# A change to a kernel

A Trainium2 kernel in raw Bass. Each change is traced through the code before it is run; then its result is given, and at the end why.

## The inputs

From the reference program:

~~~python
kernel_name = 'mk_sandwich_d1_jaxref_r8_ecb6a4'
~~~

The reference program's inputs, by name, type and shape:

~~~text
L0_attn_x: float32 [16, 256, 256]
L0_attn_in_proj_w: float32 [1288, 256]
L0_attn_conv_w: float32 [768, 4]
L0_attn_conv_b: float32 [768]
L0_attn_dt_bias: float32 [8]
L0_attn_A_log: float32 [8]
L0_attn_D: float32 [8]
L0_attn_norm_w: float32 [512]
L0_attn_out_proj_w: float32 [256, 512]
L0_ffn_gate_w: float32 [64, 256]
L0_ffn_w_gate: float32 [64, 176, 256]
L0_ffn_w_up: float32 [64, 176, 256]
L0_ffn_w_down: float32 [64, 256, 176]
L0_ffn_sh_gate: float32 [352, 256]
L0_ffn_sh_up: float32 [352, 256]
L0_ffn_sh_down: float32 [256, 352]
~~~

## The kernel

This version passes the check below. Parts that the changes do not touch are left out, as marked.

~~~python
from contextlib import ExitStack
import numpy as np
import concourse.bass as bass
from concourse import mybir
FP32 = mybir.dt.float32
BF16 = mybir.dt.bfloat16
I32 = mybir.dt.int32
U32 = mybir.dt.uint32
ALU = mybir.AluOpType
ACT = mybir.ActivationFunctionType
AX = mybir.AxisListType
P = 128
NB, SEQ, DM = 16, 256, 256
NT = NB * SEQ
TPB = SEQ // P
KD = DM // P
DI, DS, NH, HD, KW = 512, 128, 8, 64, 4
CD = DI + 2 * DS
CT = CD // P
XT = DI // P
CB, CC = XT, XT + 1
DIN = 2 * DI + 2 * DS + NH
# ... lines 23 to 31 stand in the diff
FT = (FS + P - 1) // P
F2 = FS - (FT - 1) * P
NSLOT = NE * CAP
NQ = NE * CAPT // P
SKIP = 1 << 20
EPS = 1e-5
LOW = -1e30
PER = dict(
    tensor=dict(a_xT_ps=1, a_xbc_ps=CT // 2, a_z_ps=TPB, a_dt_ps=1,
                b_small_ps=1, b_cum_ps=TPB, b_xs_ps=TPB, b_st_ps=1, b_yd_ps=TPB, b_yo_ps=1,
                d_yT_ps=TPB, d_out_ps=1, c_hT_ps=1, c_lg_ps=1, p_pos_ps=1,
                e_T_ps=KD, e_G_ps=3, e_tail=1, e_D_ps=2, s_U_ps=3, s_D_ps=1),
# ... lines 44 to 46 left out
    vector=dict(n_stats=5, n_norm=TPB, a_conv=(KW - 1) * CT, a_dtx=1, a_dt=2,
                b_small=4, b_xdt=3, b_m1=1, b_y=4, d_ms=1, d_ao=7, d_aon=TPB, d_h=5, d_hn=TPB,
                c_top=9, p_slot=17, e_xTv=1, e_hid=2, e_eov=1, s_hid=2, s_acc=20),
    gpsimd=dict(n_rstd=1, b_m0=1, b_skip=TPB, b_yg=TPB, d_rms=1, d_rs=1, d_x1=TPB, d_hrs=1,
                e_gidx=1, e_sidx=1, s_rs=1, s_out=TPB),
# ... lines 52 to 54 left out
def build(nc, T):
    ctx = ExitStack()
    with ctx:
        def sb(name, shape, dt=FP32, stack=ctx):
            return stack.enter_context(nc.sbuf_tensor(name, shape, dt))
        def sem(name):
            return ctx.enter_context(nc.semaphore(name))
        def pair(name):
            return [sem(name + "0"), sem(name + "1")]
        S = {name: sem(name) for name in ROUND}
        ld_x0, ld_x1, ld_w, ld_small, ld_c = (sem("ld_" + n) for n in "x0 x1 w small c".split())
        st_table, st_h, ld_table = sem("st_table"), pair("st_h"), sem("ld_table")
        sc_table, ld_gu, ld_dn, ga_x, sc_y, ld_y, st_out = (
            pair(n) for n in "sc_table ld_gu ld_dn ga_x sc_y ld_y st_out".split())
        const_pool, const_dve, const_act = sem("const_pool"), sem("const_dve"), sem("const_act")
# ... lines 70 to 77 stand in the diff
        ident = sb("ident", [P, P])
        ones = sb("ones", [P, P])
        neghalf = sb("neghalf", [P, TPB])
        zero_row = sb("zero_row", [P, DM])
        wsu = sb("wsu", [P, KD, 2 * FS])
        wsd = sb("wsd", [P, FT, DM])
        cnt_i = sb("cnt_i", [P, NE + 1], I32)
        we = [sb(f"we{i}", [P, KD * GW + DM]) for i in range(2)]
        we1 = [sb(f"we1{i}", [P, DM]) for i in range(2)]
        tok_idx = sb("tok_idx", [P, NE * CAPT], I32)
        row_idx = sb("row_idx", [P, NE * CAPT], I32)
# ... lines 89 to 98 left out
        win = sa("win", [P, KD, DIN])
        wo = sa("wo", [P, XT, DM])
        wg = sa("wg", [P, KD, NE])
# ... lines 102 to 113 left out
        xT = sa("xT", [P, KD, SEQ])
# ... lines 115 to 124 left out
        M = sa("M", [P, TPB, NH, P])
        xs, xdt, skip, yg, yT = (sa(n, [P, TPB, DI]) for n in "xs xdt skip yg yT".split())
        xw, state, yoff, junk = (sa(n, [P, DI]) for n in "xw state yoff junk".split())
        wleft, ecum = sa("wleft", [P, NH]), sa("ecum", [P, NH])
        ss, ms, rms = (sa(n, [P, TPB]) for n in "ss ms rms".split())
        ao, aon, h = (sa(n, [P, TPB, DM]) for n in "ao aon h".split())
        b_stt, b_mv, b_ve, b_rst = sa("b_stt", [P, TPB, 6]), sa("b_mv", [P, TPB, 2]), sa("b_ve", [P, TPB]), sa("b_rst", [P, TPB])
        h_st, h_mv, h_ve, h_rst = sa("h_st", [P, TPB, 6]), sa("h_mv", [P, TPB, 2]), sa("h_ve", [P, TPB]), sa("h_rst", [P, TPB])
        hTb = sa("hTb", [P, KD, SEQ])
# ... lines 134 to 136 left out
        nmx, esum, rsum, s6, s6e, r6 = (sa(n, [P, TPB]) for n in "nmx esum rsum s6 s6e r6".split())
        e64 = sa("e64", [P, TPB, NE])
        ixf, e6, pk, slot, over, fits, p6, w6 = (
            sa(n, [P, TPB, TOPK]) for n in "ixf e6 pk slot over fits p6 w6".split())
        oh = sa("oh", [P, TPB, TOPK, NE])
        sel = sa("sel", [P, TPB, TOPK, NE])
        chosen = sa("chosen", [P, TPB, NE], BF16)
        slot_i = [sa(f"slot_i{i}", [P, TPB * TOPK], I32) for i in range(2)]
        pa.close()
        pb = ExitStack()
# ... lines 147 to 162 stand in the diff
        cacc, cn = sbb("cacc", [P, TPB, DM]), sbb("cn", [P, TPB, DM])
        c_st, c_mv, c_ve, c_rs = sbb("c_st", [P, TPB, 6]), sbb("c_mv", [P, TPB, 2]), sbb("c_ve", [P, TPB]), sbb("c_rs", [P, TPB])
        fin = [sbb(f"fin{i}", [P, TPB, DM]) for i in range(2)]
        pb.close()
        bank = [ctx.enter_context(nc.psum_tensor(f"bank{i}", [P, 512], FP32)) for i in range(8)]
        h_dram = nc.dram_tensor("h_rows", [NT, DM], FP32, kind="Internal").ap()
        table = nc.dram_tensor("slot_table", [NSLOT, 2], FP32, kind="Internal").ap()
        y_rows = nc.dram_tensor("y_rows", [NT * TOPK, DM], FP32, kind="Internal").ap()
        def start(eng, which):
            for name, k in PER[which].items():
                eng.sem_inc(S[name], CREDIT * k)
        def hold(eng):
            if eng is nc.gpsimd:
                eng.sem_inc(tick_pool, 1)
            elif eng is nc.sync:
                eng.sem_inc(tick_sp, 1)
        def hold_dve(i):
            if not isinstance(i, int):
                nc.vector.sem_inc(tick_dve, 1)
        def wait(eng, s, value):
            if isinstance(value, int) and value == 0:
                return
            eng.wait_ge(s, value)
            if not isinstance(value, int):
                hold(eng)
        def need(eng, name, i, n=None):
            if isinstance(i, int):
                if i < 0:
                    return
                if name[0] in "nabdcp":
                    i = min(i, NB - 1)
            k = ROUND[name]
            wait(eng, S[name], i * k + ((k if n is None else n) + CREDIT * k))
        def pipeline(eng, items, lags, work, peel=0):
            lo = max(lags) + max(lags) % 2 + peel
            hi = items + min(lags)
            hi -= (hi - lo) % 2
            def at(m, par, n=None):
                out = []
                for lag in lags:
                    q = par - lag
                    on = n is None or 0 <= n - lag < items
                    out.append((m * 2 + q, m + q // 2, q % 2) if on else None)
                return out
            for n in range(min(lags), lo):
                work(*at(n // 2, n % 2, n))
            with eng.Fori(lo // 2, hi // 2) as m:
                for par in range(2):
# ... lines 211 to 216 stand in the diff
                eng.wait_ge(sc_table[q], NB // 2 * TPB * TOPK * 16)
                eng.wait_ge(st_h[q], (NB // 2 + 1) * 16)
        block = ctx.enter_context(nc.Block())
        @block.sync
        def _(sp):
            for q in range(2):
                sp.sem_inc(st_h[q], 16)
            sp.dma_start(x_all[:, 0:TPB * DM].rearrange("p (t d) -> p t d", d=DM),
# ... lines 225 to 231 left out
            sp.dma_start(x_all[:, TPB * DM:].rearrange("p (t d) -> p t d", d=DM),
# ... lines 233 to 236 left out
            sp.dma_start(table.rearrange("(p s) c -> p s c", p=P), table0[:]).then_inc(st_table, 16)
            def load_gate_up(e, m, par):
                need(sp, "e_G_ps", e - 2)
                need(sp, "e_tail", e - 2)
                sp.dma_start(we[par][:, 0:KD * GW], T["we"][bass.ts(e, P), 0:KD * GW]).then_inc(ld_gu[par], 16)
            def load_down(e, m, par):
                need(sp, "e_D_ps", e - 2)
                need(sp, "e_tail", e - 2)
                sp.dma_start(we[par][:, KD * GW:], T["we"][bass.ts(e, P), KD * GW:]).then_inc(ld_dn[par], 16)
                sp.dma_start(we1[par][0:F1, :], T["we1"][bass.ts(e, F1), :]).then_inc(ld_dn[par], 16)
# ... lines 247 to 256 left out
            sp.dma_start(tab[:], table.rearrange("(q g s) c -> g q s c", g=P, s=P)).then_inc(ld_table, 16)
            most = sp.value_load(cnt_i[0:1, NE:NE + 1])
            with sp.If(most > CAP):
                sp.dma_start(y_rows.rearrange("(p r) d -> p r d", p=P),
                             zero_row[:, None, :].to_broadcast([P, NT * TOPK // P, DM])).then_inc(y_zero, 16)
                sp.wait_ge(y_zero, 16)
                sp.sem_inc(tick_sp, 1)
            sp.sem_inc(y_ready, 1)
# ... lines 265 to 267 left out
            with sp.Fori(2, NE // 2) as m:
                for par in range(2):
                    load_gate_up(m * 2 + par, m, par)
                    load_down(m * 2 + par - 1, m - 1 + par, 1 - par)
            load_down(NE - 1, NE // 2 - 1, 1)
            def load_y(b, m, par):
                need(sp, "s_acc", b - 2, 12)
                sp.dma_start(yb[par][:], y_rows[bass.ts(b, SEQ * TOPK), :].rearrange(
                    "(t p k) d -> p t k d", p=P, k=TOPK)).then_inc(ld_y[par], 16)
            def store_out(b, m, par):
                need(sp, "s_out", b)
                sp.dma_start(T["out"][bass.ts(b, SEQ), :].rearrange("(t p) d -> p t d", p=P), fin[par][:]
                             ).then_inc(st_out[par], 16)
            for q in range(2):
# ... lines 282 to 287 stand in the diff
                for par in range(2):
                    store_out(m * 2 + par - 2, m - 1, par)
                    load_y(m * 2 + par, m, par)
            for b in range(NB - 2, NB):
                store_out(b, b // 2, b % 2)
            for q in range(2):
                sp.wait_ge(st_out[q], (NB // 2 + 1) * 16)
        @block.gpsimd
        def _(pool):
            start(pool, "gpsimd")
            for q in range(2):
                pool.sem_inc(st_out[q], 16)
            pool.memset(table0[:, :, 0:1], 0.0)
            pool.memset(table0[:, :, 1:2], float(SKIP)).then_inc(const_pool, 1)
            pool.memset(we1[0][:], 0.0)
            pool.memset(we1[1][:], 0.0).then_inc(const_pool, 1)
# ... lines 304 to 308 left out
            pool.memset(step_pay[:, :, 1:2], float(SEQ * TOPK))
# ... lines 310 to 338 left out
            def rows(n, b, d, f):
# ... lines 340 to 358 left out
                if b:
                    need(pool, "b_y", b[0] - 1)
                    for t in range(TPB):
                        need(pool, "b_xs", b[0], t + 1)
                        pool.tensor_tensor(skip[:, t], xs[:, t], Dx[:].rearrange("p h d -> p (h d)"), ALU.mult
                                           ).then_inc(S["b_skip"], 1)
                if d:
                    need(pool, "d_ao", d[0])
                    pool.tensor_tensor(b_rst[:], b_ve[:], neghalf[:], ALU.pow).then_inc(S["d_rs"], 1)
                    for t in range(TPB):
                        need(pool, "d_aon", d[0], t + 1)
                        xrow = x_all[:, bass.ts(d[0] * TPB + t, DM)]
# ... lines 371 to 375 left out
                if b:
                    for t in range(TPB):
                        need(pool, "b_y", b[0], 1 if t == 0 else 4)
                        pool.tensor_tensor(yg[:, t], yg[:, t], zs[b[2]][:, t], ALU.mult).then_inc(S["b_yg"], 1)
            pipeline(pool, NB, [0, 2, 3, 6], rows)
            phase_a_over(pool)
            for i in range(2):
                pool.memset(hid[i][:], 0.0)
# ... lines 384 to 441 stand in the diff
                    need(pool, "s_acc", b[0], 18)
                    pool.tensor_tensor(c_rs[:], c_ve[:], neghalf[:], ALU.pow).then_inc(S["s_rs"], 1)
                    wait(pool, st_out[b[2]], (b[1] + 1) * 16)
                    for t in range(TPB):
                        need(pool, "s_acc", b[0], 19 + t)
                        pool.tensor_tensor(fin[b[2]][:, t], cn[:, t], x_all[:, bass.ts(b[0] * TPB + t, DM)],
                                           ALU.add).then_inc(S["s_out"], 1)
            pipeline(pool, NB, [1], finish)
        @block.tensor
        def _(pe):
            start(pe, "tensor")
            def mm(out, lhsT, rhs, first=True, last=True):
                return nc.tensor.matmul(out, lhsT, rhs, start=first, stop=last)
            def rotate(out, in_):
                return nc.tensor.transpose(out, in_, ident[:])
# ... lines 457 to 460 left out
            def transposed(out, src):
                for k in range(KD):
                    for t in range(TPB):
                        last = rotate(out[:, k * SEQ + t * P:k * SEQ + (t + 1) * P], src[:, t, bass.ts(k, P)])
                return last
            def cumulate(b, t, banks):
                for half in range(2):
                    out = bank[banks[half]]
                    mm(out[:], ident16[:], mask4[:], True, False)
                    for hh in range(NH // 2):
                        at = half * (NH // 2) + hh
                        last = mm(out[:, bass.ts(hh, P)], dA[b[2]][:, t, at:at + 1].to_broadcast([P, P]), tri[:],
                                  False, hh == NH // 2 - 1)
                last.then_inc(S["b_cum_ps"], 1)
            def project(a, k0, out):
                for k in range(k0, k0 + 2):
                    for dd in range(KD):
                        last = mm(out[:, bass.ts(k % 2, SEQ)], win[:, dd, DI + k * P:DI + (k + 1) * P],
                                  xT[:, dd, :], dd == 0, dd == KD - 1)
                last.then_inc(S["a_xbc_ps"], 1)
            def within(b, t, out):
                for hh in range(NH):
                    last = mm(out[:, bass.ts(hh, HD)], M[:, t, hh, :], xdt[:, t, bass.ts(hh, HD)])
                last.then_inc(S["b_yd_ps"], 1)
            def mamba(a, b, d, c, p):
# ... lines 486 to 489 left out
                if b:
                    B = xbc[b[2]]
# ... lines 492 to 499 left out
                    rotate(bank[4][:, 384:512], B[:, CB, 0:P]).then_inc(S["b_small_ps"], 1)
                if p:
# ... lines 502 to 504 left out
                    for t in range(TPB):
# ... lines 506 to 509 left out
                        last = mm(out, ones16[:], cnt16[:], False, True)
                    last.then_inc(S["p_pos_ps"], 1)
# ... lines 512 to 515 left out
                if d:
                    need(pe, "b_exp", d[0])
                    need(pe, "a_z", d[0] + 1)
                    for t in range(TPB):
                        need(pe, "b_yg", d[0], t + 1)
                        for k in range(XT):
                            last = rotate(bank[3 * t][:, bass.ts(k, P)], yg[:, t, bass.ts(k, P)])
                        last.then_inc(S["d_yT_ps"], 1)
# ... lines 524 to 532 left out
                if d:
                    for t in range(TPB):
                        need(pe, "d_yT", d[0], t + 1)
                        for k in range(XT):
                            last = mm(bank[0][:, bass.ts(t, DM)], yT[:, t, bass.ts(k, P)], wo[:, k, :],
                                      k == 0, k == XT - 1)
                    last.then_inc(S["d_out_ps"], 1)
                if b:
                    need(pe, "a_xT", b[0] + 1)
                    need(pe, "d_yT", b[0] - 1)
                    for t in range(TPB):
                        for k in range(XT):
                            last = rotate(bank[2 + t][:, bass.ts(k, P)], B[:, k, bass.ts(t, P)])
                        last.then_inc(S["b_xs_ps"], 1)
                if a:
# ... lines 548 to 552 left out
                    for t in range(TPB):
                        for dd in range(KD):
                            last = mm(bank[4][:, bass.ts(t, NH)], xT[:, dd, bass.ts(t, P)],
                                      win[:, dd, DI + CD:DIN], dd == 0, dd == KD - 1)
                    last.then_inc(S["a_dt_ps"], 1)
                if c:
                    need(pe, "c_hT", c[0])
                    need(pe, "b_small", c[0] + 2)
                    for t in range(TPB):
                        for dd in range(KD):
                            last = mm(bank[4][:, P + t * NE:P + (t + 1) * NE], hTb[:, dd, bass.ts(t, P)], wg[:, dd, :],
                                      dd == 0, dd == KD - 1)
                    last.then_inc(S["c_lg_ps"], 1)
# ... lines 566 to 569 left out
                if a:
                    need(pe, "b_xs", a[0] - 1)
                    for t in range(TPB):
                        for dd in range(KD):
                            last = mm(bank[2 + t][:], xT[:, dd, bass.ts(t, P)], win[:, dd, 0:DI],
                                      dd == 0, dd == KD - 1)
                        last.then_inc(S["a_z_ps"], 1)
                if b:
# ... lines 578 to 580 left out
                    mm(bank[6][:], BT[:], xw[:]).then_inc(S["b_st_ps"], 1)
# ... lines 582 to 586 left out
                    mm(bank[7][:], B[:, CC, P:2 * P], state[:]).then_inc(S["b_yo_ps"], 1)
                    need(pe, "b_m1", b[0])
                    within(b, 1, bank[6])
            pipeline(pe, NB, [1, 2, 3, 4, 5], mamba)
            need(pe, "p_slot", NB - 1)
            mm(bank[0][:, 0:NE], ones16[:], cnt16[:]).then_inc(cnt_ps, 1)
            phase_a_over(pe)
            pe.wait_ge(ld_table, 16)
            for q in range(NQ):
                for f in range(2):
# ... lines 597 to 658 stand in the diff
            need(pe, "e_hid", NE - 1)
            pe.wait_ge(ld_c, 32)
            def shared(u, d):
                if u:
                    o = 3 * u[2]
                    need(pe, "s_hid", u[0] - 2)
                    cols = bass.ts(u[0], SEQ)
                    for k, parts in enumerate((((0, P), (P, P)), ((FS, P), (FS + P, P)),
                                               ((2 * P, F2), (FS + 2 * P, F2)))):
                        for i, (at, n) in enumerate(parts):
                            for dd in range(KD):
                                last = mm(bank[o + k][0:n, bass.ts(i, SEQ)], wsu[:, dd, at:at + n],
                                          hT_all[:, dd, cols], dd == 0, dd == KD - 1)
                        last.then_inc(S["s_U_ps"], 1)
                if d:
                    need(pe, "s_hid", d[0])
                    need(pe, "s_acc", d[0] - 2, 3)
                    for t in range(TPB):
                        for f in range(FT):
                            n = P if f < FT - 1 else F2
                            last = mm(bank[6 + d[2]][:, bass.ts(t, DM)], s_hd[0:n, f, bass.ts(t, P)],
                                      wsd[0:n, f, :], f == 0, f == FT - 1)
                    last.then_inc(S["s_D_ps"], 1)
            pipeline(pe, NB, [0, 1], shared)
        @block.scalar
        def _(act):
# ... lines 685 to 699 left out
            def mamba(a, b, d, c, p):
# ... lines 701 to 710 left out
                if a:
                    need(act, "a_xT_ps", a[0])
                    need(act, "a_z_ps", a[0] - 1)
                    f(xT[:].rearrange("p k s -> p (k s)"), bank[2][:], ACT.Copy).then_inc(S["a_xT"], 1)
                if p:
                    need(act, "c_top", p[0], 7)
                    need(act, "p_slot", p[0] - 1)
                    for t in range(TPB):
                        f(e64[:, t], lg[:, t], ACT.Exp, bias=nmx[:, t:t + 1], accum_out=esum[:, t:t + 1]
                          ).then_inc(S["p_exp"], 1)
                        f(e6[:, t], mx[:, t, 0:TOPK], ACT.Exp, bias=nmx[:, t:t + 1]).then_inc(S["p_exp"], 1)
# ... lines 722 to 729 left out
                if d:
                    need(act, "d_out_ps", d[0] - 1)
                    for t in range(TPB):
                        need(act, "d_yT_ps", d[0], t + 1)
                        f(yT[:, t], bank[3 * t][:], ACT.Copy).then_inc(S["d_yT"], 1)
                if c:
                    need(act, "c_hT_ps", c[0])
                    need(act, "c_lg_ps", c[0] - 1)
                    f(hTb[:].rearrange("p k s -> p (k s)"), bank[5][:], ACT.Copy).then_inc(S["c_hT"], 1)
# ... lines 739 to 743 left out
                if b:
                    need(act, "b_skip", b[0] - 1)
                    need(act, "b_xdt", b[0] - 1)
                    for t in range(TPB):
                        need(act, "b_xs_ps", b[0], t + 1)
                        f(xs[:, t], bank[2 + t][:], ACT.Copy).then_inc(S["b_xs"], 1)
# ... lines 750 to 754 left out
                if a:
# ... lines 756 to 764 left out
                    for t in range(TPB):
                        need(act, "a_z_ps", a[0], t + 1)
                        f(zs[a[2]][:, t], bank[2 + t][:], ACT.Silu).then_inc(S["a_z"], 1)
                if b:
                    need(act, "b_st_ps", b[0])
                    need(act, "b_yo_ps", b[0] - 1)
                    f(state[:], bank[6][:], ACT.Copy).then_inc(S["b_st"], 1)
                if a:
                    need(act, "a_conv", a[0])
                    need(act, "b_yo_ps", a[0] - 2)
# ... lines 775 to 812 stand in the diff
                    o = 3 * u[2]
                    need(act, "s_hid", u[0] - 1)
                    need(act, "s_U_ps", u[0], 1)
                    f(s_sg[:, 0:2, :].rearrange("p k s -> p (k s)"), bank[o][:], ACT.Silu).then_inc(S["s_silu"], 1)
                    need(act, "s_U_ps", u[0])
                    f(s_sg[0:F2, 2, :], bank[o + 2][0:F2, 0:SEQ], ACT.Silu).then_inc(S["s_silu"], 1)
            pipeline(act, NB, [0], shared)
        @block.vector
        def _(dve):
# ... lines 822 to 826 left out
            v.tensor_scalar(negA[:], expA[:], -1.0, None, ALU.mult).then_inc(const_dve, 1)
            v.tensor_copy(Dx[:], hpar[:, 2, :][:, :, None].to_broadcast([P, NH, HD])).then_inc(const_dve, 1)
            for k in range(XT):
                v.tensor_scalar(wo[:, k, :], wo[:, k, :], normw[:, k:k + 1], None, ALU.mult).then_inc(const_dve, 1)
# ... lines 831 to 834 left out
            def moments(name, n, src, st, mv, ve):
                item, base = name
                hold_dve(base)
                for t in range(TPB):
                    v.bn_stats(out=st[:, t, :], in_=src(t)).then_inc(S[item], 1)
# ... lines 840 to 850 left out
            def taps(a, k0, out):
                need(dve, "a_conv0", a[0], k0 + 2)
                for s in range(1, KW):
                    for k in range(k0, k0 + 2):
                        if s > 1:
                            need(dve, "a_conv", a[0], k0 * (KW - 1) + (s - 2) * 2 + k % 2 + 1)
                        v.scalar_tensor_tensor(
                            out=acc[:, k, s:], in0=out[:, k % 2 * SEQ:(k % 2 + 1) * SEQ - s],
                            scalar=convp[:, k, KW - 1 - s:KW - s], in1=acc[:, k, s:],
                            op0=ALU.mult, op1=ALU.add).then_inc(S["a_conv"], 1)
            def mamba(n, a, b, d, c, p):
# ... lines 862 to 879 left out
                if d:
                    need(dve, "d_ss", d[0])
                    need(dve, "d_rms", d[0] - 1)
                    v.tensor_scalar(ms[:], ss[:], 1.0 / DI, EPS, ALU.mult, ALU.add).then_inc(S["d_ms"], 1)
                if n:
                    need(dve, "n_rstd", n[0])
                    need(dve, "a_xT_ps", n[0] - 1)
                    for t in range(TPB):
                        v.tensor_scalar(xn[:, t], x_all[:, bass.ts(n[0] * TPB + t, DM)], a_mv[:, t, 0:1],
                                        a_rs[:, t:t + 1], ALU.subtract, ALU.mult).then_inc(S["n_norm"], 1)
# ... lines 890 to 911 left out
                if d:
                    need(dve, "d_rs", d[0])
                    for t in range(TPB):
                        v.tensor_scalar(aon[:, t], ao[:, t], b_mv[:, t, 0:1], b_rst[:, t:t + 1],
                                        ALU.subtract, ALU.mult).then_inc(S["d_aon"], 1)
# ... lines 917 to 923 left out
                if d:
                    need(dve, "d_hrs", d[0])
                    need(dve, "c_hT_ps", d[0] - 1)
                    wait(dve, st_h[1 - d[2]], (d[1] + (1 if d[2] == 0 else 2)) * 16)
                    for t in range(TPB):
                        v.tensor_scalar(h[:, t], x_all[:, bass.ts(d[0] * TPB + t, DM)], h_mv[:, t, 0:1],
                                        h_rst[:, t:t + 1], ALU.subtract, ALU.mult).then_inc(S["d_hn"], 1)
# ... lines 931 to 944 left out
                if c:
# ... lines 946 to 955 left out
                    v.tensor_scalar(nmx[:], mx[:, :, 0], -1.0, None, ALU.mult).then_inc(S["c_top"], 1)
                    need(dve, "c_top", c[0], 5)
                    v.tensor_copy(ixf[:], ix[:, :, 0:TOPK]).then_inc(S["c_top"], 1)
# ... lines 959 to 961 left out
                if a:
# ... lines 963 to 968 left out
                    v.tensor_tensor(dA[a[2]][:], dt[a[2]][:], negA[:, None, :].to_broadcast([P, TPB, NH]),
                                    ALU.mult).then_inc(S["a_dt"], 1)
# ... lines 971 to 990 left out
            def places(p):
                def nth(i):
                    need(dve, "p_slot", p[0], i)
                def done(ins):
# ... lines 995 to 1014 left out
                done(v.tensor_reduce(out=s6[:], in_=p6[:], axis=AX.X, op=ALU.add))
                wait(dve, sc_table[p[2]], p[1] * (TPB * TOPK * 16))
                done(v.tensor_tensor(slot_i[p[2]][:].rearrange("p (t k) -> p t k", t=TPB), slot[:], over[:],
                                     ALU.add))
                nth(11)
                done(v.tensor_scalar(s6e[:], s6[:], 1e-20, None, ALU.add))
                done(v.tensor_tensor(pay[p[2]][:], pay[1 - p[2]][:], step_pay[:], ALU.add))
                nth(13)
                done(v.reciprocal(r6[:], s6e[:]))
                nth(15)
                done(v.tensor_tensor(w6[:], p6[:], bc(r6[:], TOPK), ALU.mult))
                nth(16)
                done(v.tensor_tensor(w_all[:, bass.ts(p[0], TPB * TOPK)].rearrange("p (t k) -> p t k", t=TPB),
                                     w6[:], fits[:], ALU.mult))
            pipeline(dve, NB, [0, 1, 2, 3, 4, 5], mamba, peel=2)
            dve.wait_ge(cnt_ps, 1)
            v.tensor_copy(cnt_i[:, 0:NE], bank[0][:, 0:NE]).then_inc(cnt_sb, 1)
            v.tensor_reduce(out=cnt[:, 0:1], in_=bank[0][:, 0:NE], axis=AX.X, op=ALU.max).then_inc(cnt_sb, 1)
            dve.wait_ge(cnt_sb, 2)
            v.tensor_copy(cnt_i[:, NE:NE + 1], cnt[:, 0:1]).then_inc(cnt_sb, 1)
            phase_a_over(dve)
            dve.wait_ge(tab_ps, 2 * NQ)
            for q in range(NQ):
# ... lines 1038 to 1045 stand in the diff
                    need(dve, "e_G_ps", t[0] - 2)
                    v.tensor_copy(xgT[t[2]][:, 1, :], bank[1][:]).then_inc(S["e_xTv"], 1)
                if g:
                    need(dve, "e_D_ps", g[0] - 2)
                    need(dve, "e_G_ps", g[0])
                    need(dve, "e_silu", g[0], 1)
                    v.tensor_tensor(hid[g[2]][:, 0, :], sg[g[2]][:, 0, :], bank[3][:], ALU.mult
                                    ).then_inc(S["e_hid"], 1)
# ... lines 1054 to 1077 stand in the diff
                    need(dve, "s_D_ps", u[0] - 1)
                    need(dve, "s_U_ps", u[0])
                    need(dve, "s_silu", u[0])
                    v.tensor_tensor(s_hd[:, 0:2, :].rearrange("p k s -> p (k s)"),
                                    s_sg[:, 0:2, :].rearrange("p k s -> p (k s)"), bank[o + 1][:], ALU.mult
                                    ).then_inc(S["s_hid"], 1)
                    v.tensor_tensor(s_hd[0:F2, 2, :], s_sg[0:F2, 2, :], bank[o + 2][0:F2, SEQ:2 * SEQ], ALU.mult
                                    ).then_inc(S["s_hid"], 1)
                if d:
                    def nth(n):
                        need(dve, "s_acc", d[0], n)
                    def done(ins):
                        ins.then_inc(S["s_acc"], 1)
                    need(dve, "s_acc", d[0] - 1)
                    done(v.tensor_copy(wb[:].rearrange("p t k -> p (t k)"),
                                       w_all[:, bass.ts(d[0], TPB * TOPK)]))
                    nth(1)
                    wait(dve, ld_y[d[2]], (d[1] + 1) * 16)
                    need(dve, "s_D_ps", d[0])
                    for k in range(TOPK):
                        for t in range(TPB):
                            if k:
                                nth(2 * k + t)
                            prev = cacc[:, t] if k else bank[6 + d[2]][:, bass.ts(t, DM)]
# ... lines 1102 to 1112 left out
def kernel(**inputs):
# ... lines 1114 to 1125 left out
    arrays = dict(
# ... lines 1127 to 1135 left out
        we=np.ascontiguousarray(np.concatenate([gu, down_t[:, 0:P, :]], axis=2).reshape(NE * P, -1)),
        we1=np.ascontiguousarray(down_t[:, P:, :].reshape(NE * F1, DM)),
# ... lines 1138 to 1145 left out
~~~

## The check

Each version is built for the chip and then run in the instruction-level simulator with its race detector on. The run must end, and the outputs must be finite and agree with the reference within bounds. A version can fail by a data race, a semaphore race, a deadlock, NaN or inf, wrong values, a read of memory that it has not written, or a refusal by the build. The simulator fills memory that was never written with NaN and refuses most reads of bytes that still belong to an earlier tile. The race detector takes semaphore waits and drains, with what follows from them, as order. Queue order serves between TensorE's matmuls and transposes, except in the row-tile case below; on another engine it does not order a compute instruction's write after an earlier compute instruction's read, whatever the distance. It also counts as data races, when nothing orders them, two engines on one PSUM bank and 32-partition quadrant, reads included; two matmuls from different row tiles of one tiling mode into one bank and quadrant; and two Pool instructions in which different Q7 cores both read or both write the same 16 partitions, the cores being counted from each operand's start partition. A wait on an engine's compute instruction covers its earlier compute instructions. Most reads of SBUF or PSUM bytes last written under another tensor's name are refused, padding included.

## Change 1, to the kernel above

~~~diff
--- before.py
+++ after.py
@@ -23,9 +23,10 @@
 NE, TOPK, FE, FS = 64, 6, 176, 352
 CAP = 2 * ((NT * TOPK + NE - 1) // NE)
 CAPT = CAP // P
-MAIN = 4
-MR = MAIN * P
-EXTRA = CAPT - MAIN
+MAIN = 3
+WIDE = MAIN + 1
+WR = WIDE * P
+TAIL = CAPT - WIDE
 F1 = FE - P
 UO = 64
 GW = 2 * P + UO + F1
@@ -70,8 +71,9 @@
         tick_sp, tick_pool, tick_dve = sem("tick_sp"), sem("tick_pool"), sem("tick_dve")
         cnt_ps, cnt_sb, tab_ps, tab_sb = sem("cnt_ps"), sem("cnt_sb"), sem("tab_ps"), sem("tab_sb")
         y_zero, y_ready = sem("y_zero"), sem("y_ready")
-        t_idx, t_ga, t_T_ps, t_xT, t_G_ps, t_silu, t_hid, t_D_ps, t_eo, t_sc = (
-            sem("t_" + n) for n in "idx ga T_ps xT G_ps silu hid D_ps eo sc".split())
+        ga_w, sc_w, w_idx = pair("ga_w"), pair("sc_w"), sem("w_idx")
+        t_idx, t_ga, t_T_ps, t_xT, t_G_ps, t_silu, t_hid, t_D_ps, t_eo, t_sc, t_free = (
+            sem("t_" + n) for n in "idx ga T_ps xT G_ps silu hid D_ps eo sc free".split())
         x_all = sb("x_all", [P, NT // P * DM])
         hT_all = sb("hT_all", [P, KD, NT])
         w_all = sb("w_all", [P, NT // P * TOPK])
@@ -147,16 +149,17 @@
         def sbb(name, shape, dt=FP32):
             return sb(name, shape, dt, pb)
         tab = sbb("tab", [P, NQ, P, 2])
-        xg = [sbb(f"xg{i}", [P, MAIN, DM]) for i in range(2)]
-        xgT = [sbb(f"xgT{i}", [P, KD, MR]) for i in range(2)]
-        g_idx = [sbb(f"g_idx{i}", [P, MAIN], I32) for i in range(2)]
-        s_idx = [sbb(f"s_idx{i}", [P, MAIN], I32) for i in range(2)]
-        sg = [sbb(f"sg{i}", [P, 2, MR]) for i in range(2)]
-        hid = [sbb(f"hid{i}", [P, 2, MR]) for i in range(2)]
-        eo = [sbb(f"eo{i}", [P, MAIN, DM]) for i in range(2)]
-        t_xg, t_out = sbb("t_xg", [P, DM]), sbb("t_out", [P, DM])
-        t_xgT, t_sg, t_hd = (sbb(n, [P, 2, P]) for n in "t_xgT t_sg t_hd".split())
-        t_i = sbb("t_i", [P, 2], I32)
+        xg = [sbb(f"xg{i}", [P, WIDE, DM]) for i in range(2)]
+        xgT = [sbb(f"xgT{i}", [P, KD, WR]) for i in range(2)]
+        g_idx = [sbb(f"g_idx{i}", [P, WIDE], I32) for i in range(2)]
+        s_idx = [sbb(f"s_idx{i}", [P, WIDE], I32) for i in range(2)]
+        sg = [sbb(f"sg{i}", [P, 2, WR]) for i in range(2)]
+        hid = [sbb(f"hid{i}", [P, 2, WR]) for i in range(2)]
+        eo = [sbb(f"eo{i}", [P, WIDE, DM]) for i in range(2)]
+        t_xg, t_out = (sbb(n, [P, TAIL, DM]) for n in "t_xg t_out".split())
+        t_xgT, t_sg, t_hd = (sbb(n, [P, 2, TAIL * P]) for n in "t_xgT t_sg t_hd".split())
+        t_gi, t_si = sbb("t_gi", [P, TAIL], I32), sbb("t_si", [P, TAIL], I32)
+        dummy = [sbb(f"dummy{i}", [P, 2]) for i in range(2)]
         s_sg, s_hd = sbb("s_sg", [P, FT, SEQ]), sbb("s_hd", [P, FT, SEQ])
         yb = [sbb(f"yb{i}", [P, TPB, TOPK, DM]) for i in range(2)]
         wb = sbb("wb", [P, TPB, TOPK])
@@ -211,6 +214,13 @@
                     work(*at(m, par))
             for n in range(hi, items + max(lags)):
                 work(*at(n // 2, n % 2, n))
+        def count_of(eng, e):
+            return eng.value_load(cnt_i[0:1, bass.ds(e, 1)])
+        def counters(eng, *names):
+            regs = [eng.alloc_register(n) for n in names]
+            for reg in regs:
+                eng.reg_mov(reg, 0)
+            return regs
         def phase_a_over(eng):
             eng.wait_ge(cnt_sb, 3)
             for q in range(2):
@@ -282,6 +292,7 @@
                 sp.wait_ge(sc_y[q], NE // 2 * MAIN * 16)
             sp.wait_ge(y_ready, 1)
             sp.wait_ge(const_pool, 6)
+            sp.wait_ge(w_idx, 1)
             load_y(0, 0, 0)
             load_y(1, 0, 1)
             with sp.Fori(1, NB // 2) as m:
@@ -384,58 +395,62 @@
             pool.memset(t_hd[:], 0.0).then_inc(const_pool, 1)
             pool.wait_ge(tab_sb, 2 * NQ)
             pool.wait_ge(y_ready, 1)
-            tails = pool.alloc_register("pool_tails")
-            pool.reg_mov(tails, 0)
+            for i in range(2):
+                pool.dma_start(dummy[i][:], table.rearrange("(p s) c -> p s c", p=P)[:, i, :]).then_inc(sc_w[i], 16)
+            pool.sem_inc(t_free, 1)
+            n_ga, n_sc = counters(pool, "pool_tail_gathers", "pool_tail_scatters")
             def gather(e, m, par):
                 need(pool, "e_T_ps", e - 2)
-                wait(pool, ga_x[par], m * (MAIN * 16))
-                pool.tensor_copy(g_idx[par][:], tok_idx[:, bass.ds(e * CAPT, MAIN)]).then_inc(S["e_gidx"], 1)
+                pool.tensor_copy(g_idx[par][:], tok_idx[:, bass.ds(e * CAPT, WIDE)]).then_inc(S["e_gidx"], 1)
                 need(pool, "e_gidx", e)
+                def load(to, idx, j, done):
+                    pool.indirect_dma_start(to[:, j, :], None, h_dram,
+                                            bass.IndirectOffsetOnAxis(ap=idx[:, j:j + 1], axis=0),
+                                            bounds_check=NT - 1, oob_is_err=False).then_inc(done, 16)
                 for j in range(MAIN):
-                    pool.indirect_dma_start(
-                        xg[par][:, j, :], None, h_dram,
-                        bass.IndirectOffsetOnAxis(ap=g_idx[par][:, j:j + 1], axis=0),
-                        bounds_check=NT - 1, oob_is_err=False).then_inc(ga_x[par], 16)
+                    load(xg[par], g_idx[par], j, ga_x[par])
+                n = count_of(pool, e)
+                with pool.If(n > MAIN * P):
+                    load(xg[par], g_idx[par], MAIN, ga_w[par])
+                with pool.If(n > WR):
+                    r = pool.snap(n_ga)
+                    wait(pool, t_T_ps, r + 1)
+                    pool.tensor_copy(t_gi[:], tok_idx[:, bass.ds(e * CAPT + WIDE, TAIL)]).then_inc(t_idx, 1)
+                    pool.reg_add(n_ga, n_ga, 1)
+                    wait(pool, t_idx, r + pool.snap(n_sc) + 1)
+                    for j in range(TAIL):
+                        load(t_xg, t_gi, j, t_ga)
             def scatter(e, m, par):
-                wait(pool, sc_y[par], m * (MAIN * 16))
-                pool.tensor_copy(s_idx[par][:], row_idx[:, bass.ds(e * CAPT, MAIN)]).then_inc(S["e_sidx"], 1)
-                need(pool, "e_sidx", e)
                 need(pool, "e_eoa", e)
                 need(pool, "e_eov", e)
+                pool.tensor_copy(s_idx[par][:], row_idx[:, bass.ds(e * CAPT, WIDE)]).then_inc(S["e_sidx"], 1)
+                need(pool, "e_sidx", e)
+                def store(src, idx, j, done):
+                    pool.indirect_dma_start(y_rows, bass.IndirectOffsetOnAxis(ap=idx[:, j:j + 1], axis=0),
+                                            src[:, j, :], None, bounds_check=NT * TOPK - 1, oob_is_err=False
+                                            ).then_inc(done, 16)
                 for j in range(MAIN):
-                    pool.indirect_dma_start(
-                        y_rows, bass.IndirectOffsetOnAxis(ap=s_idx[par][:, j:j + 1], axis=0),
-                        eo[par][:, j, :], None, bounds_check=NT * TOPK - 1, oob_is_err=False
-                    ).then_inc(sc_y[par], 16)
-            def tail(e):
-                n = pool.value_load(cnt_i[0:1, bass.ds(e, 1)])
-                with pool.If(n > MR):
-                    r = pool.snap(tails)
-                    for j in range(EXTRA):
-                        i = r * EXTRA + j
-                        if j:
-                            wait(pool, t_sc, i * 16)
-                        pool.tensor_copy(t_i[:, 0:1], tok_idx[:, bass.ds(e * CAPT + (MAIN + j), 1)])
-                        pool.tensor_copy(t_i[:, 1:2], row_idx[:, bass.ds(e * CAPT + (MAIN + j), 1)]).then_inc(t_idx, 1)
-                        wait(pool, t_idx, i + 1)
-                        pool.indirect_dma_start(t_xg[:], None, h_dram,
-                                                bass.IndirectOffsetOnAxis(ap=t_i[:, 0:1], axis=0),
-                                                bounds_check=NT - 1, oob_is_err=False).then_inc(t_ga, 16)
-                        wait(pool, t_eo, i + 1)
-                        pool.indirect_dma_start(y_rows, bass.IndirectOffsetOnAxis(ap=t_i[:, 1:2], axis=0),
-                                                t_out[:], None, bounds_check=NT * TOPK - 1, oob_is_err=False
-                                                ).then_inc(t_sc, 16)
-                    wait(pool, t_sc, (r * EXTRA + EXTRA) * 16)
-                    pool.reg_add(tails, tails, 1)
+                    store(eo[par], s_idx[par], j, sc_y[par])
+                n = count_of(pool, e)
+                with pool.If(n > MAIN * P):
+                    store(eo[par], s_idx[par], MAIN, sc_w[par])
+                with pool.If(n > WR):
+                    r = pool.snap(n_sc)
+                    pool.tensor_copy(t_si[:], row_idx[:, bass.ds(e * CAPT + WIDE, TAIL)]).then_inc(t_idx, 1)
+                    wait(pool, t_idx, r + pool.snap(n_ga) + 1)
+                    wait(pool, t_eo, r + 1)
+                    for j in range(TAIL):
+                        store(t_out, t_si, j, t_sc)
+                    wait(pool, t_sc, (r + 1) * (16 * TAIL))
+                    pool.sem_inc(t_free, 1)
+                    pool.reg_add(n_sc, n_sc, 1)
                 pool.sem_inc(tick_pool, 1)
-            def expert_rows(g, t, d):
+            def expert_rows(g, d):
                 if d:
                     scatter(*d)
                 if g:
                     gather(*g)
-                if t:
-                    tail(t[0])
-            pipeline(pool, NE, [0, 3, 5], expert_rows, peel=2)
+            pipeline(pool, NE, [0, 5], expert_rows, peel=2)
             pool.sem_inc(const_pool, 1)
             def finish(b):
                 if b:
@@ -597,62 +612,77 @@
                     rotate(bank[f][:, bass.ts(q, P)], tab[:, q, :, f]).then_inc(tab_ps, 1)
             pe.wait_ge(tab_sb, 2 * NQ)
             pe.wait_ge(const_pool, 5)
-            tails = pe.alloc_register("pe_tails")
-            pe.reg_mov(tails, 0)
-            def gate_up(par, out, xT_, cols):
-                for k, (at, n) in enumerate(((0, P), (P, P), (2 * P, UO + F1))):
-                    for d in range(KD):
-                        last = mm(out(k)[0:n], we[par][:, d * GW + at:d * GW + at + n], xT_[:, d, cols],
-                                  d == 0, d == KD - 1)
-                    yield last
-            def down(par, out, hd, cols):
-                mm(out, hd[:, 0, cols], we[par][:, KD * GW:], True, False)
-                return mm(out, hd[:, 1, cols], we1[par][:], False, True)
+            pe.sem_inc(t_T_ps, 1)
+            n_ga, n_tail = counters(pe, "pe_wide0", "pe_wide1"), counters(pe, "pe_tails")[0]
+            def gate_up(par, xT_, at, n, done):
+                for k, (col, m) in enumerate(((0, P), (P, P), (2 * P, UO + F1))):
+                    for dd in range(KD):
+                        last = mm(bank[2 + k][0:m, at:at + n], we[par][:, dd * GW + col:dd * GW + col + m],
+                                  xT_[:, dd, at:at + n], dd == 0, dd == KD - 1)
+                    if done is not None:
+                        last.then_inc(done, 1)
+            def down(par, out, hd, j):
+                mm(out, hd[:, 0, bass.ts(j, P)], we[par][:, KD * GW:], True, False)
+                return mm(out, hd[:, 1, bass.ts(j, P)], we1[par][:], False, True)
             def expert(t, g, d):
                 if t:
-                    wait(pe, ga_x[t[2]], (t[1] + 1) * (MAIN * 16))
                     need(pe, "e_xTa", t[0] - 1)
                     need(pe, "e_xTv", t[0] - 1)
+                    n = count_of(pe, t[0])
+                    with pe.If(n > MAIN * P):
+                        r = pe.snap(n_ga[t[2]])
+                        wait(pe, ga_w[t[2]], (r + 1) * 16)
+                        for k in range(KD):
+                            rotate(bank[k][:, bass.ts(MAIN, P)], xg[t[2]][:, MAIN, bass.ts(k, P)])
+                        pe.reg_add(n_ga[t[2]], n_ga[t[2]], 1)
+                    wait(pe, ga_x[t[2]], (t[1] + 1) * (MAIN * 16))
                     for k in range(KD):
                         for j in range(MAIN):
                             last = rotate(bank[k][:, bass.ts(j, P)], xg[t[2]][:, j, bass.ts(k, P)])
                         last.then_inc(S["e_T_ps"], 1)
                 if g:
+                    n = count_of(pe, g[0])
+                    r = pe.snap(n_tail)
+                    with pe.If(n > WR):
+                        pe.wait_ge(t_ga, (r + 1) * (16 * TAIL))
+                        for k in range(KD):
+                            for j in range(TAIL):
+                                last = rotate(bank[7][:, (k * TAIL + j) * P:(k * TAIL + j + 1) * P],
+                                              t_xg[:, j, bass.ts(k, P)])
+                        last.then_inc(t_T_ps, 1)
                     wait(pe, ld_gu[g[2]], (g[1] + 1) * 16)
                     need(pe, "e_xTa", g[0])
                     need(pe, "e_xTv", g[0])
                     need(pe, "e_silu", g[0] - 1)
                     need(pe, "e_hid", g[0] - 1)
-                    for last in gate_up(g[2], lambda k: bank[2 + k], xgT[g[2]], slice(0, MR)):
-                        last.then_inc(S["e_G_ps"], 1)
-                    n = pe.value_load(cnt_i[0:1, bass.ds(g[0], 1)])
-                    with pe.If(n > MR):
-                        r = pe.snap(tails)
-                        wait(pe, ld_dn[g[2]], (g[1] + 1) * 32)
-                        for j in range(EXTRA):
-                            i = r * EXTRA + j
-                            pe.wait_ge(t_ga, (i + 1) * 16)
-                            for k in range(KD):
-                                last = rotate(bank[7][:, bass.ts(k, P)], t_xg[:, bass.ts(k, P)])
-                            last.then_inc(t_T_ps, 1)
-                            pe.wait_ge(t_xT, i + 1)
-                            for last in gate_up(g[2], lambda k: bank[7][:, bass.ts(k, P)], t_xgT, slice(0, P)):
-                                pass
-                            last.then_inc(t_G_ps, 1)
-                            pe.wait_ge(t_hid, (i + 1) * 2)
-                            down(g[2], bank[7][:, 0:DM], t_hd, slice(0, P)).then_inc(t_D_ps, 1)
-                        pe.wait_ge(t_eo, r * EXTRA + EXTRA)
-                        pe.reg_add(tails, tails, 1)
-                    pe.sem_inc(S["e_tail"], 1)
+                    with pe.If(n > MAIN * P):
+                        gate_up(g[2], xgT[g[2]], MAIN * P, P, None)
+                    gate_up(g[2], xgT[g[2]], 0, MAIN * P, S["e_G_ps"])
                 if d:
                     wait(pe, ld_dn[d[2]], (d[1] + 1) * 32)
                     need(pe, "e_hid", d[0])
                     need(pe, "e_eoa", d[0] - 1)
                     need(pe, "e_eov", d[0] - 1)
+                    m = count_of(pe, d[0])
+                    with pe.If(m > MAIN * P):
+                        down(d[2], bank[6][:, DM:2 * DM], hid[d[2]], MAIN)
                     for j in range(MAIN):
-                        last = down(d[2], bank[5 + j // 2][:, bass.ts(j % 2, DM)], hid[d[2]], bass.ts(j, P))
-                        if j % 2:
+                        last = down(d[2], bank[5 + j // 2][:, bass.ts(j % 2, DM)], hid[d[2]], j)
+                        if j:
                             last.then_inc(S["e_D_ps"], 1)
+                if g:
+                    with pe.If(n > WR):
+                        wait(pe, ld_dn[g[2]], (g[1] + 1) * 32)
+                        need(pe, "e_hid", g[0])
+                        pe.wait_ge(t_xT, r + 1)
+                        gate_up(g[2], t_xgT, 0, TAIL * P, t_G_ps)
+                        pe.wait_ge(t_hid, (r + 1) * 2)
+                        for j in range(TAIL):
+                            last = down(g[2], bank[7][:, bass.ts(j, DM)], t_hd, j)
+                        last.then_inc(t_D_ps, 1)
+                        pe.wait_ge(t_eo, r + 1)
+                        pe.reg_add(n_tail, n_tail, 1)
+                    pe.sem_inc(S["e_tail"], 1)
             pipeline(pe, NE, [2, 3, 4], expert)
             need(pe, "e_eoa", NE - 1)
             need(pe, "e_eov", NE - 1)
@@ -775,38 +805,38 @@
                     f(xbc[a[2]][:], acc[:], ACT.Silu).then_inc(S["a_act"], 1)
             pipeline(act, NB, [1, 2, 3, 4, 5], mamba)
             phase_a_over(act)
-            tails = act.alloc_register("act_tails")
-            act.reg_mov(tails, 0)
+            n_tail, = counters(act, "act_tails")
             def expert(t, g, d):
                 if t:
                     need(act, "e_T_ps", t[0], 1)
                     need(act, "e_G_ps", t[0] - 2)
                     f(xgT[t[2]][:, 0, :], bank[0][:], ACT.Copy).then_inc(S["e_xTa"], 1)
                 if g:
+                    n = count_of(act, g[0])
+                    r = act.snap(n_tail)
+                    with act.If(n > WR):
+                        act.wait_ge(t_T_ps, r + 2)
+                        f(t_xgT[:].rearrange("p k s -> p (k s)"), bank[7][:], ACT.Copy).then_inc(t_xT, 1)
                     need(act, "e_hid", g[0] - 2)
                     need(act, "e_G_ps", g[0], 1)
                     f(sg[g[2]][:, 0, :], bank[2][:], ACT.Silu).then_inc(S["e_silu"], 1)
                     need(act, "e_G_ps", g[0])
                     f(sg[g[2]][0:F1, 1, :], bank[4][0:F1], ACT.Silu).then_inc(S["e_silu"], 1)
-                    n = act.value_load(cnt_i[0:1, bass.ds(g[0], 1)])
-                    with act.If(n > MR):
-                        r = act.snap(tails)
-                        for j in range(EXTRA):
-                            i = r * EXTRA + j
-                            act.wait_ge(t_T_ps, i + 1)
-                            f(t_xgT[:].rearrange("p k s -> p (k s)"), bank[7][:, 0:KD * P], ACT.Copy).then_inc(t_xT, 1)
-                            act.wait_ge(t_G_ps, i + 1)
-                            f(t_sg[:, 0, :], bank[7][:, 0:P], ACT.Silu).then_inc(t_silu, 1)
-                            f(t_sg[0:F1, 1, :], bank[7][0:F1, 2 * P:3 * P], ACT.Silu).then_inc(t_silu, 1)
-                            act.wait_ge(t_D_ps, i + 1)
-                            f(t_out[:], bank[7][:, 0:DM], ACT.Copy).then_inc(t_eo, 1)
-                        act.reg_add(tails, tails, 1)
-                    act.nop()
                 if d:
                     need(act, "e_D_ps", d[0], 1)
                     wait(act, sc_y[d[2]], d[1] * (MAIN * 16))
                     f(eo[d[2]][:, 0:2, :].rearrange("p j d -> p (j d)"), bank[5][:], ACT.Copy
                       ).then_inc(S["e_eoa"], 1)
+                if g:
+                    with act.If(n > WR):
+                        act.wait_ge(t_G_ps, r * 3 + 3)
+                        f(t_sg[:, 0, :], bank[2][:, 0:TAIL * P], ACT.Silu).then_inc(t_silu, 1)
+                        f(t_sg[0:F1, 1, :], bank[4][0:F1, 0:TAIL * P], ACT.Silu).then_inc(t_silu, 1)
+                        act.wait_ge(t_D_ps, r + 1)
+                        act.wait_ge(t_free, r + 1)
+                        f(t_out[:].rearrange("p j d -> p (j d)"), bank[7][:], ACT.Copy).then_inc(t_eo, 1)
+                        act.reg_add(n_tail, n_tail, 1)
+                    act.nop()
             pipeline(act, NE, [2, 3, 4], expert, peel=2)
             def shared(u):
                 if u:
@@ -1038,8 +1068,7 @@
                 v.tensor_copy(tok_idx[:, bass.ts(q, P)], bank[0][:, bass.ts(q, P)]).then_inc(tab_sb, 1)
                 v.tensor_copy(row_idx[:, bass.ts(q, P)], bank[1][:, bass.ts(q, P)]).then_inc(tab_sb, 1)
             dve.wait_ge(const_pool, 5)
-            tails = dve.alloc_register("dve_tails")
-            dve.reg_mov(tails, 0)
+            n_w, n_tail = counters(dve, "dve_wide0", "dve_wide1"), counters(dve, "dve_tails")[0]
             def expert(t, g, d):
                 if t:
                     need(dve, "e_T_ps", t[0])
@@ -1054,24 +1083,32 @@
                     need(dve, "e_silu", g[0])
                     v.tensor_tensor(hid[g[2]][0:F1, 1, :], sg[g[2]][0:F1, 1, :], bank[4][UO:UO + F1], ALU.mult
                                     ).then_inc(S["e_hid"], 1)
-                    n = dve.value_load(cnt_i[0:1, bass.ds(g[0], 1)])
-                    with dve.If(n > MR):
-                        r = dve.snap(tails)
-                        for j in range(EXTRA):
-                            i = r * EXTRA + j
-                            dve.wait_ge(t_silu, (i + 1) * 2)
-                            v.tensor_tensor(t_hd[:, 0, :], t_sg[:, 0, :], bank[7][:, P:2 * P], ALU.mult
-                                            ).then_inc(t_hid, 1)
-                            v.tensor_tensor(t_hd[0:F1, 1, :], t_sg[0:F1, 1, :], bank[7][UO:UO + F1, 2 * P:3 * P],
-                                            ALU.mult).then_inc(t_hid, 1)
-                        dve.reg_add(tails, tails, 1)
+                if d:
+                    need(dve, "e_D_ps", d[0])
+                    n = count_of(dve, d[0])
+                    wait(dve, sc_y[d[2]], d[1] * (MAIN * 16))
+                    r = dve.snap(n_w[d[2]])
+                    wait(dve, sc_w[d[2]], (r + 1) * 16)
+                    with dve.If(n > MAIN * P):
+                        v.tensor_copy(eo[d[2]][:, MAIN, :], bank[6][:, DM:2 * DM])
+                        dve.reg_add(n_w[d[2]], n_w[d[2]], 1)
+                    v.tensor_copy(eo[d[2]][:, 2, :], bank[6][:, 0:DM]).then_inc(S["e_eov"], 1)
+                if g:
+                    n = count_of(dve, g[0])
+                    with dve.If(n > WR):
+                        r = dve.snap(n_tail)
+                        dve.wait_ge(t_silu, r * 2 + 2)
+                        v.tensor_tensor(t_hd[:, 0, :], t_sg[:, 0, :], bank[3][:, 0:TAIL * P], ALU.mult
+                                        ).then_inc(t_hid, 1)
+                        v.tensor_tensor(t_hd[0:F1, 1, :], t_sg[0:F1, 1, :], bank[4][UO:UO + F1, 0:TAIL * P],
+                                        ALU.mult).then_inc(t_hid, 1)
+                        dve.reg_add(n_tail, n_tail, 1)
                     dve.nop()
-                if d:
-                    need(dve, "e_D_ps", d[0])
-                    wait(dve, sc_y[d[2]], d[1] * (MAIN * 16))
-                    v.tensor_copy(eo[d[2]][:, 2:4, :].rearrange("p j d -> p (j d)"), bank[6][:]
-                                  ).then_inc(S["e_eov"], 1)
             pipeline(dve, NE, [2, 3, 4], expert, peel=2)
+            for i in range(2):
+                dve.wait_ge(sc_w[i], dve.snap(n_w[i]) * 16 + 16)
+                dve.sem_inc(tick_dve, 1)
+            dve.sem_inc(w_idx, 1)
             def shared(u, d):
                 if u:
                     o = 3 * u[2]
~~~

### Trace

**Step 1. The hunks, in order.** NT=4096, TOPK=6, NE=64 give CAP=768 and CAPT=6.
- Constants: MAIN=3, WIDE=4, WR=512, TAIL=2.
- Semaphores: pairs `ga_w` and `sc_w`; `w_idx`, `t_free`.
- SBUF: the `t_` buffers double; `t_gi`, `t_si`, `dummy` are new.
- Helpers: `count_of`, `counters`.
- SP: waits `w_idx` before `load_y`.
- Pool: column 3 goes under `n > 384`; columns 4-5 go in one tail under `n > 512`, gathered in `gather`, scattered in `scatter`. The waits on `ga_x` and `sc_y` go.
- PE: wide column before the main columns; the tail is split around `d`.
- ACT: tail split likewise; DVE: tail in one block after `d`, eo column 3 copied conditionally.

**Step 2. Space and shapes.** The old slots had four columns and WIDE is 4, so xg to eo keep their size. Growth is about 5 KiB. Phase B sums to roughly 91 KiB; the persistent tiles shown are near 88 KiB. That is about 180 of 208 KiB. `tok_idx[e*6+4 : e*6+6]` for e=63 ends at 384, the width.

**Step 3. Increment counts.** `e_D_ps` is 2: `if j:` increments at j=1 (bank 5 full) and j=2 (bank 6 low half). ACT's `need(act, "e_D_ps", d[0], 1)` therefore sees bank 5 complete. `e_T_ps` stays 2, `e_G_ps` 3. `sc_y` gains 48 per expert on both sides, 1536 at the end.

**Step 4. Does a removed wait expose g_idx?** Expert e rewrites `g_idx[par]` after `need(pool, "e_T_ps", e - 2)`. PE increments that only after waiting `ga_x` for e-2 and, if wide, `ga_w` at (r+1)*16. Those gathers have landed, so the index reads are over, and xg column 3 has been read as well.

**Step 5. Does it expose s_idx?** The copy now follows `e_eoa` and `e_eov` of e. ACT waited `sc_y` at m*48 first, which covers the main scatters of e-2. DVE waited `sc_w` at (r+1)*16, r being the wide experts of that parity so far, plus the dummy's 16. First trip: r=0, wait 16, met by the dummy. After one wide: 32. So index and eo column 3 are free before reuse.

**Step 6. Can a different increment meet those waits?** The next `sc_w` increment follows `e_eov`, hence DVE's wait. The next `ga_w` follows `e_T_ps`, hence PE's wait. `t_idx` mixes gather and scatter copies, but each is waited at the sum of both counters: r+n_sc+1 and r+n_ga+1. `r` is a snap taken before `reg_add`. The two DMAs on `t_ga` are awaited only at the full 32, which suits the Trainium skill's rule that only the whole count proves landing.

**Step 7. PSUM in the wide path.** PE takes `e_xTa`/`e_xTv` of t-1 before writing columns 384:512 of banks 0 and 1. In gate_up all four needs precede the wide matmuls; in down, `e_eoa`/`e_eov` do. Does the main group's start flag damage the wide result? The Trainium skill says first_mm clears bits, not data, and the wide group has already finished. Main increments come later on PE, where matmuls complete in program order, so they cover the wide writes.

**Step 8. Narrow experts read stale columns.** ACT reads all columns of banks 0, 2, 4 and DVE those of banks 1, 3, 4 (of bank 4, each its own partitions). With n≤384 columns 384:512 are not rewritten. Phase A wrote bank 0 (`d_out`, both halves), 2 and 3 (z), and 4 (`rotate(bank[4][:, 384:512]`). Bank 1's phase A writer is among the left-out lines; the 512-column `project` and `cumulate` are candidates. Stale results stay in column 3 of xgT and hid, which only the wide branch reads. xg and eo column 3 are likewise touched only there.

**Step 9. Tail data path.** Rotates fill bank 7 as four 128-column blocks; ACT copies after `t_T_ps` r+2 (initial 1 plus r+1). Tail gate_up reuses banks 2-4 after `need(pe, "e_hid", g[0])`, which implies both silu reads. `t_G_ps` gains 3 per tail, matched by r*3+3; `t_silu` 2 by r*2+2. PE waits `t_eo` before the next rotate. `t_out` is guarded by `t_free` r+1, raised after `t_sc` is complete. `t_hd` is zeroed before `const_pool` 5. `e_tail` follows the `t_eo` wait, so the weights stay.

**Step 10. Can the split tail deadlock?** Pool iteration e waits in `gather(e)` for the previous tail's rotates. If that is e-1, PE must finish iteration e+1, including tail e-2, whose ACT copy needs `t_free` from the tail before it. If that one is e-3 or e-4, its scatter comes at Pool iteration e+2 or e+1, after the blocked gather: a cycle. It takes tails at e, e-1, e-2 and one of e-3, e-4. Each needs more than 512 rows where the mean is 384. With two adjacent tails, e-3 and e-2, Pool reaches `scatter(e-3)` freely. The cycle depends on data; four overloaded experts among five neighbours is unlikely under fairly balanced routing.

**Step 11. End of experts.** `load_y` needs every scatter. Main: `sc_y`. Tails: Pool waited `t_sc`, then `const_pool` 6. Wide: DVE waits `sc_w` at n_w*16+16, then `w_idx`. The dummy reads `table` after phase_a_over's `sc_table` wait.

**Step 12. Builder points.** `gather` ends in an If at the loop end on Pool, where other engines place a nop or increment, and there are more snaps and loads. The Trainium skill does not say whether either matters; neither is counted as a fault.

**Step 13. Forecast.** No certain fault was found. The riskiest new access is DVE's copy into eo column 3 while an older wide scatter may still read it; `wait(dve, sc_w[d[2]], (r + 1) * 16)` closes it. The residual danger is the clustered-tail hang of step 10, then a builder limit. A pass is expected.

Verdict before the run: it passes the check (chance of passing: 73 in 100).

### Result

The version passed the check.

## Why change 1 passed

A near version failed with a data race:

~~~text
RaceCondition: Single-core race (core 0)
WRITE(s_idx1) without proper synchronization with prior op READ(s_idx1) that updates sc_w1 to 32, but this WRITE only waited on sc_w1 >= 16.
Prior Instruction I-1380 :  PL DMACopy out=[dt.float32@y_rows_set:[[256, 24576], [1, 256]]] in=[dt.float32@eo1_set+768:[[1024, 128], [1, 256]], dt.int32@s_idx1_set+3:[[4, 128], [1, 1]], R[Pool_val_24575_1378]] queue=qPoolDynamic mode=Copy oob_is_err=False cce_op=AluOpType.bypass single_packet=False ant_dge_precooked=False  update:S[sc_w1]+=16
Current Instruction I-1576 :  PL TensorCopy out=[dt.int32@s_idx1_set:[[4, 128], [1, 4]]] in=[dt.int32@row_idx_set:R[Pool_tmp_1583][[384, 128], [1, 4]]]  update:S[e_sidx]++1
~~~

From that version to this one:

~~~diff
--- before.py
+++ after.py
@@ -1088,7 +1088,7 @@
                     n = count_of(dve, d[0])
                     wait(dve, sc_y[d[2]], d[1] * (MAIN * 16))
+                    r = dve.snap(n_w[d[2]])
+                    wait(dve, sc_w[d[2]], (r + 1) * 16)
                     with dve.If(n > MAIN * P):
-                        r = dve.snap(n_w[d[2]])
-                        wait(dve, sc_w[d[2]], (r + 1) * 16)
                         v.tensor_copy(eo[d[2]][:, MAIN, :], bank[6][:, DM:2 * DM])
                         dve.reg_add(n_w[d[2]], n_w[d[2]], 1)
~~~

The place most likely to break is the reuse of `s_idx[par]`. Each wide scatter reads column 3 of it, and the old Pool wait on `sc_y` before the index copy is gone. Pool's copy now follows `need(pool, "e_eov", e)`. DVE raises `e_eov` only after `wait(dve, sc_w[d[2]], (r + 1) * 16)`, and this version runs that wait for every expert, wide or narrow. With one earlier wide expert of the parity it asks for 32: 16 from the dummy and 16 from the scatter.

The near version put the snap and the wait inside `dve.If(n > MAIN * P)`. By the code, a wide expert's scatter takes `sc_w1` to 32, a later narrow expert of that parity skips the wait, and Pool overwrites `s_idx1` ordered only after 16; a wide one would have waited for 32. The message names this pair: DMA I-1380 reads `s_idx1_set+3`, and I-1576 writes `s_idx1_set`. The old `eo` column 3 was still safe there, because only wide experts write it and they waited.

The deciding rule comes from the check and the message: the overwrite must be ordered after the DMA's read, here by a wait on its `sc_w1` increment. What the near version's race would do on a chip is not run.

The trace in hindsight. Step 5 decided it: it followed `sc_w` through to both the index tile and `eo` column 3, giving 16 on the first trip and 32 after one wide expert. It did not remark that the wait must stand outside the If. Step 13 named the `eo` copy as riskiest, while the near version lost the index tile.

Step 10 is false in "It takes tails at e, e-1, e-2 and one of e-3, e-4". With lag 5 on Pool, a tail at e and any three in e-4 to e-1 closes the cycle, for example e, e-1, e-3, e-4. The passing version has this hazard; such inputs are not run.

Step 8 rested on left-out lines for bank 1. The pass settles that for the simulator, and step 12's doubts for the build.

To carry over. When a buffer is rewritten on every trip but an asynchronous DMA reads it only on some, check that after each such DMA its wait is passed before the next rewrite, whichever branch the trips in between take.
